# A change to a kernel

A Trainium2 kernel in raw Bass. Each change is traced through the code before it is run; then its result is given, and at the end why.

## The inputs

The reference program's inputs, by name, type and shape:

~~~text
x: float32 [32, 64, 256]
ctx_512: float32 [32, 1601, 64]
L0_xattn_Wq: float32 [256, 256]
L0_xattn_Wkv_expand: float32 [512, 64]
L0_xattn_Wout: float32 [256, 256]
L0_attn_Wq: float32 [256, 2048]
L0_attn_Wk: float32 [256, 512]
L0_attn_Wv: float32 [256, 512]
L0_attn_Wo: float32 [2048, 256]
L0_ffn_norm_w: float32 [256]
L0_ffn_w_gv: float32 [2048, 256]
L0_ffn_w_out: float32 [256, 1024]
~~~

## The kernel

This version passes the check below. Parts that the changes do not touch are left out, as marked.

~~~python
from contextlib import ExitStack
import numpy as np
import concourse.bass as bass
from concourse import mybir
F32 = mybir.dt.float32
F32R = mybir.dt.float32r
BF16 = mybir.dt.bfloat16
ALU = mybir.AluOpType
ACT = mybir.ActivationFunctionType
AX = mybir.AxisListType
ADD_ALL = bass.bass_isa.ReduceOp.add
P = 128
BATCH, SQ, D = 32, 64, 256
L = 64
ROWS = BATCH * SQ
TILES = ROWS // P
CT = 4
CHUNKS = TILES // CT
CR = CT * P
CB = CR // SQ
KD = D // P
XH, XD = 16, 16
OCT = 8
HQ = 4
XV = XD + 1
AH, AG, AD = 16, 4, 128
PAIRS = AH // 2
GH = AH // AG
FH = 4 * D
FK = FH // P
HALF = FH // 2
EPS = 1e-5
QB = 127.0
STEP, INV, WORTH = 0, 1, 2
ROUND = 1.5 * 2.0 ** 23
PIECE = 512
U = 4
UNITS = TILES // 2
LATE = 3 * CT // 2 - 2
SLOTS = 3 * CT
def build(nc, x, ctxT, x_wqT, x_wkT, x_wvT, x_woutT, a_wq, a_wk, a_wv, a_wo, f_norm, f_wgvT, f_woutT,
          c_ident, c_causal, c_cosq, c_cosk, out):
    es = ExitStack()
    with es:
        def sb(name, shape, dt=F32):
            return es.enter_context(nc.sbuf_tensor(name, shape, dt))
        def sem(name):
            return es.enter_context(nc.semaphore(name))
        xres = sb("xres", [P, TILES, D])
        ident = sb("ident", [P, P])
        ident_bf = sb("ident_bf", [P, P], BF16)
        causal = sb("causal", [P, SQ])
        causal_bf = sb("causal_bf", [P, OCT * SQ], BF16)
        cosq = sb("cosq", [P, SQ])
        cosk = sb("cosk", [P, SQ])
        power = sb("power", [P, 2 * CT])
        round_bias = sb("round_bias", [P, 1])
        unround_bias = sb("unround_bias", [P, 1])
        bn = sb("bn", [P, CT, 6])
        mv_c = sb("mv_c", [P, CT, 2])
        carrier = sb("carrier", [P, 4 + CHUNKS])
        mv = sb("mv", [P, TILES, 2])
        veps = sb("veps", [P, 4, TILES])
        rstd = sb("rstd", [P, 4, TILES])
        hn = sb("hn", [P, CT, D])
        hT_hi = sb("hT_hi", [P, KD, CR], F32R)
        hT_lo = sb("hT_lo", [P, KD, CR], F32R)
        stage = sb("stage", [P, 2, PIECE])
        wq_hi = sb("wq_hi", [P, KD, AH * AD], F32R)
        wq_lo = sb("wq_lo", [P, KD, AH * AD], F32R)
        wkv_hi = sb("wkv_hi", [P, 2, KD, AG * AD], F32R)
        wkv_lo = sb("wkv_lo", [P, 2, KD, AG * AD], F32R)
        wo_hi = sb("wo_hi", [P, AH, D], F32R)
        wo_lo = sb("wo_lo", [P, AH, D], F32R)
        wgv = sb("wgv", [P, KD, 2 * FH], BF16)
        wdown = sb("wdown", [P, FK, D], BF16)
        sc_sb = sb("sc_sb", [P, 2, 1024])
        pT_sb = sb("pT_sb", [P, 2, 1024])
        qT_sb = sb("qT_sb", [P, 1024])
        small = sb("small", [P, 8, 16])
        wabs = sb("wabs", [P, 2, CHUNKS])
        wtot = sb("wtot", [P, 2, CHUNKS])
        wmean = sb("wmean", [P, 2])
        wscale = sb("wscale", [P, 2])
        winv = sb("winv", [P, 2])
        with ExitStack() as p1:
            def sb1(name, shape, dt=F32):
                return p1.enter_context(nc.sbuf_tensor(name, shape, dt))
            xwq_hi = sb1("xwq_hi", [P, KD, D], F32R)
            xwq_lo = sb1("xwq_lo", [P, KD, D], F32R)
            xwk = sb1("xwk", [P, D])
            xwv = sb1("xwv", [P, D])
            ctx_c = sb1("ctx_c", [P, 2, CR])
            kbd = sb1("kbd", [P, CB, KD, HQ, SQ])
            kraw = sb1("kraw", [P, CB, KD, SQ])
            xwout = sb1("xwout", [P, KD, D])
            vbd = sb1("vbd", [P, CB, OCT, 2, XV])
            on_sb = sb1("on_sb", [P, 2, D])
            xoT = sb1("xoT", [P, KD, P])
        with ExitStack() as p2:
            def sb2(name, shape, dt=F32):
                return p2.enter_context(nc.sbuf_tensor(name, shape, dt))
            kT = sb2("kT", [P, AG, CR])
            v_sb = sb2("v_sb", [P, CT, AG * AD])
            oT_hi = sb2("oT_hi", [P, 2, GH, CR], F32R)
            oT_lo = sb2("oT_lo", [P, 2, GH, CR], F32R)
            norm_w = sb2("norm_w", [P, D])
            uT_sb = sb2("uT_sb", [P, SLOTS, D], BF16)
            rowx = sb2("rowx", [P, 3, TILES])
            rowf = sb2("rowf", [P, U, 4])
        with ExitStack() as p3:
            def sb3(name, shape, dt=F32):
                return p3.enter_context(nc.sbuf_tensor(name, shape, dt))
            silu = sb3("silu", [P, 2, HALF])
            hid = sb3("hid", [P, 2, FH])
            hidr = sb3("hidr", [P, 2, FH])
            hidT = sb3("hidT", [P, 2, FH], BF16)
        psum = es.enter_context(nc.psum_tensor("psum", [P, 8, 512], F32))
        s_x = [sem(f"x_loaded{i}") for i in range(CHUNKS)]
        s_wk = sem("cross_wk_loaded")
        s_ident = sem("identity_loaded")
        s_wq = sem("cross_wq_loaded")
        s_const = sem("constants_loaded")
        s_wv = sem("cross_wv_loaded")
        s_wout = sem("cross_wout_loaded")
        s_ctx = [sem(f"context_loaded{i}") for i in range(2)]
        s_x0 = sem("x_first_half_loaded")
        s_piece = [sem(f"piece_loaded{i}") for i in range(2)]
        s_pieceused = sem("piece_used")
        s_out = sem("output_stored")
        s_norm = sem("norm_weights_loaded")
        s_fpiece = sem("mlp_slice_loaded")
        s_power = sem("scalars_set")
        s_kzero = [sem(f"block_diagonal_k_zero{i}") for i in range(2)]
        s_vone = sem("block_diagonal_v_steps")
        s_set_dve = sem("vector_set_up")
        s_psplit = sem("pool_split_steps")
        s_abs = sem("mlp_weights_summed")
        s_tot = sem("mlp_weight_totals")
        s_scale = sem("mlp_weight_scales")
        s_pq = sem("pool_quantise_steps")
        s_stat = sem("stats_steps")
        s_mv = sem("row_stats_ready")
        s_rstd = sem("rstd_ready")
        s_stat0 = sem("first_half_stats_steps")
        s_mv0 = sem("first_half_row_stats_ready")
        s_rstd0 = sem("first_half_rstd_ready")
        p1_hT0 = sem("p1_first_half_rows_transposed")
        p1_hi0 = sem("p1_first_half_hT_hi_ready")
        p1_lo0 = sem("p1_first_half_hT_lo_ready")
        p1_q0 = sem("p1_first_half_q_projected")
        p1_qe0 = sem("p1_first_half_q_in_sbuf")
        p1_hn = sem("p1_rows_normalised")
        p1_hT = sem("p1_rows_transposed")
        p1_hi = sem("p1_hT_hi_ready")
        p1_lo = sem("p1_hT_lo_ready")
        p1_q = sem("p1_q_projected")
        p1_k = sem("p1_k_projected")
        p1_v = sem("p1_v_projected")
        p1_qe = sem("p1_q_in_sbuf")
        p1_ke = sem("p1_k_in_sbuf")
        p1_kbd = [sem(f"p1_block_diagonal_k_ready{i}") for i in range(2)]
        p1_ve = sem("p1_v_in_sbuf")
        p1_s = sem("p1_scores_ready")
        p1_mx = sem("p1_max_ready")
        p1_sh = sem("p1_scores_shifted")
        p1_p = sem("p1_probs_ready")
        p1_pT = sem("p1_probs_transposed")
        p1_pe = sem("p1_probsT_in_sbuf")
        p1_o = sem("p1_pv_ready")
        p1_rc = sem("p1_sum_inverted")
        p1_on = sem("p1_o_normalised")
        p1_oT = sem("p1_o_transposed")
        p1_oe = sem("p1_oT_in_sbuf")
        p1_y = sem("p1_y_projected")
        p1_x = sem("p1_residual_updated")
        p2_hn = sem("p2_rows_normalised")
        p2_hT = sem("p2_rows_transposed")
        p2_hi = sem("p2_hT_hi_ready")
        p2_lo = sem("p2_hT_lo_ready")
        p2_k = sem("p2_k_projected")
        p2_v = sem("p2_v_projected")
# ... lines 183 to 227 left out
        ln_sb = stage[:, 1, :].rearrange("p (i d) -> p i d", i=2)
        def bank(i, n=1):
            return psum[:, i:i + n, :].rearrange("p b n -> p (b n)")
        def f32(ap):
            return ap.bitcast(F32)
        w_slices = [wgv[:, 0, :].bitcast(F32)[:, 0:2 * PIECE],
                    wdown[:, :, :].rearrange("p k n -> p (k n)").bitcast(F32)[:, 0:PIECE]]
        x_d = x.rearrange("(t p) c -> p t c", p=P)
        out_d = out.rearrange("(t p) c -> p t c", p=P)
        def has(c, o):
            return not isinstance(c, int) or 0 <= c * CT + o < TILES
        def attended(c, i, first):
            if i < 2:
                return [] if first else [(c - 1, AG - 1, i % 2)]
            return [(c, i // 2 - 1, i % 2)]
        def o_rows(t, g, s, e):
            rows = t[:, g % 2, :, :].rearrange("p h (s t e q) -> p s e t h q", s=2, t=2, e=2)
            return rows[:, s, e, :, :, :]
        def projected(c, i, first):
            if i < 4 and first:
                return [], []
            b, g = (c - 1, AG - 2 + i // 2) if i < 4 else (c, i // 2 - 2)
            h = GH * g + 2 * (i % 2)
            return ([(b, h), (b, h + 1)], []) if i == 3 else ([(b, h)], [(b, h + 1)])
        def centred_at(d):
            return 3 * (d - LATE) - 2
        def rounded_at(d):
            return 3 * (d - LATE)
        def turned_at(d):
            return max(2, 3 * (d - LATE) + 1)
        def unit_banks(d):
            return 2 if d < LATE else 6
        def k_on_p(w):
            return w.rearrange("(k p) n -> p k n", p=P)
# ... lines 262 to 264 left out
        def cols(dram, sbuf_list, k, n0):
            return dram[:, k, n0:n0 + PIECE], [t[:, k, n0:n0 + PIECE] for t in sbuf_list]
        att_pieces = [cols(wq_d, (wq_hi, wq_lo), k, n) for k in range(KD) for n in range(0, AH * AD, PIECE)]
        att_pieces += [cols(d, (wkv_hi[:, i], wkv_lo[:, i]), k, 0)
                       for i, d in enumerate((wk_d, wv_d)) for k in range(KD)]
        N_Q_K_V = len(att_pieces)
        att_pieces += [(wo_d[:, h:h + 2, :],
                        [t[:, h:h + 2, :].rearrange("p h n -> p (h n)") for t in (wo_hi, wo_lo)])
                       for h in range(0, AH, 2)]
        mlp_pieces = [(*cols(gv_d, (wgv,), k, n), 0) for k in range(KD) for n in range(0, 2 * FH, PIECE)]
        mlp_pieces += [(fo_d[:, k:k + 2, :], [wdown[:, k:k + 2, :].rearrange("p k n -> p (k n)")], 1)
                       for k in range(0, FK, 2)]
        N_ATT, N_MLP = len(att_pieces), len(mlp_pieces)
        CHUNK_PIECES = N_ATT // CHUNKS
        def transpose(dst, src, idn):
            return nc.tensor.matmul(dst, src, idn, start=True, stop=True, is_transpose=True)
        block = es.enter_context(nc.Block())
        @block.sync
        def _(sp):
            def load_x(c):
                sp.dma_start(xres[:, c * CT:(c + 1) * CT, :],
                             x_d[:, c * CT:(c + 1) * CT, :]).then_inc(s_x[c], 16)
            def load_piece(i):
                if i >= 2:
                    sp.wait_ge(s_pieceused, i - 1)
                dst, src = stage[:, i % 2, :], (att_pieces + mlp_pieces)[i][0]
                if len(src.shape) == 3:
                    dst = dst.rearrange("p (k n) -> p k n", k=src.shape[1])
                sp.dma_start(dst, src).then_inc(s_piece[i % 2], 16)
            def spread_k(c, half):
                bs = slice(half * CB // 2, (half + 1) * CB // 2)
                for h in range(OCT):
                    rows = slice(h * XD, (h + 1) * XD)
                    sp.dma_start(kbd[rows, bs, :, h % HQ, :], kraw[rows, bs, :, :]).then_inc(p1_kbd[half], 16)
            sp.dma_start(xres[:, 0:2, :], x_d[:, 0:2, :]).then_inc(s_x0, 16)
            sp.dma_start(xwq_raw, k_on_p(x_wqT)).then_inc(s_wq, 16)
            sp.dma_start(xres[:, 2:CT, :], x_d[:, 2:CT, :]).then_inc(s_x[0], 16)
            load_x(1)
            load_piece(0)
            load_piece(1)
            sp.wait_ge(p1_ke, 1)
            for half in range(2):
                sp.wait_ge(s_kzero[half], 1)
                spread_k(0, half)
            for c in range(2, CHUNKS):
                load_x(c)
            for i in range(2, CHUNK_PIECES):
                load_piece(i)
            for c in range(1, CHUNKS):
                sp.wait_ge(p1_ke, c + 1)
                sp.wait_ge(p1_s, c * CT - 2)
                spread_k(c, 0)
                first = c * CHUNK_PIECES
                load_piece(first)
                load_piece(first + 1)
                sp.wait_ge(p1_s, c * CT)
                spread_k(c, 1)
                for i in range(first + 2, first + CHUNK_PIECES):
                    load_piece(i)
            for i in range(N_ATT, N_ATT + N_MLP):
                load_piece(i)
            sp.wait_ge(p1_x, TILES)
            sp.dma_start(norm_w[:, :], f_norm.to_broadcast([P, D])).then_inc(s_norm, 16)
            for it in range(TILES):
                sp.wait_ge(p3_y, it + 1)
                sp.dma_start(out_d[:, bass.ds(it, 1), :], xres[:, bass.ds(it, 1), :]).then_inc(s_out, 16)
            sp.wait_ge(s_out, 16 * TILES)
        @block.gpsimd
        def _(pool):
            for half in range(2):
                nc.gpsimd.memset(kbd[:, half * CB // 2:(half + 1) * CB // 2, :, :, :], 0.0).then_inc(s_kzero[half], 1)
            pool.wait_ge(s_power, 1)
            def inv_root(use, c, ready, n_uses=1):
                pool.wait_ge(s_mv, ready)
                sl = slice(c * CT, (c + 1) * CT)
                nc.gpsimd.tensor_tensor(rstd[:, use:use + n_uses, sl], veps[:, use:use + n_uses, sl],
                                        power[:, 0:n_uses * CT].rearrange("p (u t) -> p u t", u=n_uses),
                                        ALU.pow).then_inc(s_rstd, 1)
            def split(i):
                hi, lo = att_pieces[i][1]
                pool.wait_ge(s_piece[i % 2], 16 * (i // 2 + 1))
                nc.gpsimd.tensor_scalar(hi, stage[:, i % 2, :], 1.0, None, ALU.mult).then_inc(s_psplit, 1)
                pool.wait_ge(s_psplit, i + 1)
                nc.gpsimd.tensor_tensor(lo, stage[:, i % 2, :], f32(hi), ALU.subtract).then_inc(s_pieceused, 1)
            for half, (ready, done) in enumerate(((s_mv0, s_rstd0), (s_mv, s_rstd))):
                pool.wait_ge(ready, 1)
                two = slice(2 * half, 2 * half + 2)
                nc.gpsimd.tensor_tensor(rstd[:, 0, two], veps[:, 0, two], power[:, 0:2], ALU.pow).then_inc(done, 1)
            for c in range(CHUNKS):
                for i in range(CHUNK_PIECES):
                    split(c * CHUNK_PIECES + i)
                    if i == 1 and c + 1 < CHUNKS:
                        inv_root(0, c + 1, max(2 * c, 1) + 1)
                    if i == 3 and c > 0:
                        inv_root(1, c - 1, 2 * c + 1 + (c + 1 < CHUNKS))
            pool.wait_ge(s_abs, 2 * CHUNKS)
            nc.gpsimd.partition_all_reduce(wtot[:, :, :].rearrange("p w c -> p (w c)"),
                                           wabs[:, :, :].rearrange("p w c -> p (w c)"),
                                           P, ADD_ALL).then_inc(s_tot, 1)
            pool.wait_ge(s_tot, 1)
            pool.wait_ge(p1_s, TILES)
            inv_root(1, CHUNKS - 1, 2 * CHUNKS)
            pool.wait_ge(s_scale, 1)
            for i, (src, (dst,), which) in enumerate(mlp_pieces):
                n, b = N_ATT + i, (N_ATT + i) % 2
                pool.wait_ge(s_piece[b], 16 * (n // 2 + 1))
                st = stage[:, b, :]
                nc.gpsimd.tensor_scalar(st, st, winv[:, which:which + 1], 1.0,
                                        ALU.mult, ALU.min).then_inc(s_pq, 1)
                pool.wait_ge(s_pq, 2 * i + 1)
                nc.gpsimd.tensor_scalar(st, st, -1.0, ROUND, ALU.max, ALU.add).then_inc(s_pq, 1)
                pool.wait_ge(s_pq, 2 * i + 2)
                nc.gpsimd.tensor_scalar(dst, st, -ROUND, None, ALU.add).then_inc(s_pieceused, 1)
            pool.wait_ge(s_norm, 16)
            for t in range(TILES):
                i = t % 2
                if t % CT == 0:
                    inv_root(2, t // CT, 2 * CHUNKS + t // CT + 1, n_uses=2)
                pool.wait_ge(p3_n, t + 1)
                nc.gpsimd.tensor_tensor(u_sb[:, i, :], u_sb[:, i, :], norm_w[:, :],
                                        ALU.mult).then_inc(p3_u, 1)
                nc.gpsimd.tensor_scalar(ln_sb[:, i, :], xres[:, t, :], mv[:, t, 0:1], rstd[:, 2, t:t + 1],
                                        ALU.subtract, ALU.mult).then_inc(p3_r, 1)
                pool.wait_ge(p3_r, 2 * t + 1)
                nc.gpsimd.tensor_tensor(xres[:, t, :], xres[:, t, :], ln_sb[:, i, :],
                                        ALU.add).then_inc(p3_r, 1)
        @block.scalar
        def _(act):
            def load_ctx(c):
                for r in range(2):
                    act.dma_start(ctx_c[r * L:(r + 1) * L, c % 2, :], ctxT[:, c * CR:(c + 1) * CR]).then_inc(s_ctx[c % 2], 16)
# ... lines 396 to 410 left out
            def k_front(c, banks=2):
                act.wait_ge(p1_k, c + 1)
                nc.scalar.copy(kraw[:, :, :, :].rearrange("p b m k -> p m b k"),
                               bank(banks, 2).rearrange("p (m b k) -> p m b k", m=KD, b=CB)).then_inc(p1_ke, 1)
            def v_front(c, banks=2):
                act.wait_ge(p1_v, c + 1)
# ... lines 417 to 426 left out
            def h_front(c):
                act.wait_ge(p1_hT, c + 1)
                nc.scalar.copy(hT_hi[:, :, :], bank(2, 2)).then_inc(p1_hi, 1)
            def h_front_2(c, banks=0):
                act.wait_ge(p2_hT, c + 1)
                nc.scalar.copy(hT_hi[:, :, :], bank(banks, 2)).then_inc(p2_hi, 1)
            def q_front(c):
                act.wait_ge(p1_q, c + 1)
                nc.scalar.mul(qT_sb[:, :], bank(2, 2), XD ** -0.5).then_inc(p1_qe, 1)
            def evacuate_probs(c, o):
                act.wait_ge(p1_pT, c * CT + o + 1)
                nc.scalar.copy(pT_sb[:, o % 2, :], bank(4, 2)).then_inc(p1_pe, 1)
            def evacuate_oT(c, o):
                act.wait_ge(p1_oT, c * CT + o + 1)
                nc.scalar.copy(xoT[:, :, :], psum[:, 7, D:2 * D]).then_inc(p1_oe, 1)
# ... lines 442 to 475 left out
            def first_h(half, turned, done):
                rows = slice(half * 2 * P, (half + 1) * 2 * P)
                act.wait_ge(turned, 1)
                nc.scalar.copy(hT_hi[:, :, rows], bank(2 + half).rearrange("p (k r) -> p k r", k=KD)).then_inc(done, 1)
            def first_q(half, projected, done):
                rows = slice(half * 2 * P, (half + 1) * 2 * P)
                act.wait_ge(projected, 1)
                nc.scalar.mul(qT1[:, :, rows], bank(6 + half).rearrange("p (m r) -> p m r", m=KD),
                              XD ** -0.5).then_inc(done, 1)
            k_front(0, banks=0)
# ... lines 486 to 489 left out
            first_q(1, p1_q, p1_qe)
            phase_1(0, True)
            for it in range(1, CHUNKS - 1):
                phase_1(it, True)
            phase_1(CHUNKS - 1, False)
            evacuate_probs(CHUNKS - 1, CT - 1)
            evacuate_oT(CHUNKS - 1, CT - 2)
            evacuate_oT(CHUNKS - 1, CT - 1)
            def v_front(c, j):
                act.wait_ge(p2_v, c * CT + j + 1)
                nc.scalar.copy(v_sb[:, j, :], bank(j % 2)).then_inc(p2_ve, 1)
            def evacuate_o(c, g, s, e):
                act.wait_ge(p2_o, (c * AG + g) * 2 + s + 1)
                nc.scalar.copy(o_rows(oT_hi, g, s, e),
                               bank(4 + e).rearrange("p (t h q) -> p t h q", t=2, h=GH)).then_inc(p2_oh, 1)
            def evacuate_yT(c):
                act.wait_ge(p2_y, c + 1)
                nc.scalar.copy(yT_sb[:, :, :], bank(6, 2)).then_inc(p2_ye, 1)
            def round_unit(d):
                act.wait_ge(p3_rf, 3 * d + 2)
# ... lines 510 to 517 left out
            def evacuate_unit(d):
                act.wait_ge(p3_qT, d + 1)
                t = 2 * d % SLOTS
                if 2 * d >= SLOTS:
                    act.wait_ge(p3_gv, 2 * (t + 2))
                nc.scalar.activation(uT_sb[:, t:t + 2, :], bank(unit_banks(d)), ACT.Identity,
                                     bias=unround_bias[:, 0:1]).then_inc(p3_qe, 1)
            def gate(t, h):
                act.wait_ge(p3_gv, 2 * t + h + 1)
                if t >= 1:
                    act.wait_ge(p3_h, 2 * t + h - 1)
                nc.scalar.activation(silu[:, h, :], bank(2 * h), ACT.Silu,
                                     scale=rowx[:, WORTH, t:t + 1]).then_inc(p3_sg, 1)
            def round_hidden(t):
                act.wait_ge(p3_f, 3 * t + 2)
                if t >= 2:
                    act.wait_ge(p3_hT, t - 1)
                nc.scalar.activation(hidr[:, t % 2, :], hid[:, t % 2, :], ACT.Identity,
                                     bias=round_bias[:, 0:1],
                                     scale=rowf[:, t % U, INV:INV + 1]).then_inc(p3_t2, 1)
            def evacuate_hiddenT(t):
                act.wait_ge(p3_hT, t + 1)
                if t >= 2:
                    act.wait_ge(p3_o, t - 1)
                nc.scalar.activation(hidT[:, t % 2, :], bank(4, 2), ACT.Identity,
                                     bias=unround_bias[:, 0:1]).then_inc(p3_he, 1)
            def phase_3(part):
                for j in part:
                    if j >= 1:
                        round_hidden(j - 1)
                    if j + 1 < TILES:
                        gate(j + 1, 0)
                    if j >= 1:
                        evacuate_hiddenT(j - 1)
                    if j + 1 < TILES:
                        gate(j + 1, 1)
                    for d in range(LATE, UNITS):
                        if j == turned_at(d):
                            evacuate_unit(d)
                    for d in range(LATE + 1, UNITS):
                        if j == rounded_at(d):
                            round_unit(d)
            def phase_2(c, first, more):
                for i in range(PAIRS):
                    for b, g, s in attended(c, i, first):
                        evacuate_o(b, g, s, 0)
                        evacuate_o(b, g, s, 1)
                    act.wait_ge(p2_sh, c * PAIRS + i + 1)
                    nc.scalar.activation(s2_sb, s2_sb, ACT.Exp).then_inc(p2_e, 1)
                    if i == 3 and not first:
                        evacuate_yT(c - 1)
                    if i == PAIRS - 1 and not first:
                        round_unit(2 * c - 2)
                    if i == 0 and c >= 2:
                        evacuate_unit(2 * c - 4)
                    if i == 1 and c >= 2:
                        round_unit(2 * c - 3)
                    if i == 2 and c >= 2:
                        evacuate_unit(2 * c - 3)
                    act.wait_ge(p2_pT, c * PAIRS + i + 1)
                    nc.scalar.copy(pT2[:, i // 2 % 2, :, (i % 2) * P:(i % 2 + 1) * P],
                                   bank(2).rearrange("p (t n) -> p t n", t=CT)
                                   ).then_inc(p2_pe, 1)
                    if i < 2:
                        v_front(c, 2 * i)
                        v_front(c, 2 * i + 1)
                    if i == PAIRS - 2 and more:
                        h_front_2(c + 1)
            phase_2(0, True, True)
            for it in range(1, CHUNKS - 1):
                phase_2(it, False, True)
            phase_2(CHUNKS - 1, False, False)
            for j in range(CT):
                evacuate_o(CHUNKS - 1, AG - 1, j // 2, j % 2)
            nc.scalar.preload_act_table(ACT.Silu)
            phase_3([-1, 0])
            round_hidden(0)
            evacuate_yT(CHUNKS - 1)
            gate(2, 0)
            evacuate_hiddenT(0)
            gate(2, 1)
            phase_3(range(2, TILES + 1))
        @block.vector
        def _(dve):
            nc.vector.memset(round_bias[:, :], ROUND)
            nc.vector.memset(unround_bias[:, :], -ROUND)
            nc.vector.memset(power[:, :], -0.5).then_inc(s_power, 1)
            nc.vector.memset(vbd[:, :, :, :, :], 0.0).then_inc(s_vone, 1)
            dve.wait_ge(s_vone, 1)
            nc.vector.memset(vbd[0:SQ, :, :, 0, XD:XV], 1.0)
            nc.vector.memset(vbd[SQ:P, :, :, 1, XD:XV], 1.0).then_inc(s_vone, 1)
            def chunk_stats(use, first, n):
                for j in range(CT):
                    nc.vector.bn_stats(bn[:, j, :], xres[:, first + j, :]).then_inc(s_stat, 1)
                dve.wait_ge(s_stat, n * 2 * CT + CT)
                nc.vector.memset(carrier[:, 0:1], 0.0)
                for j in range(CT):
                    nc.vector.bn_aggr(mv_c[:, j, :], bn[:, j, :]).then_inc(s_stat, 1)
                dve.wait_ge(s_stat, (n + 1) * 2 * CT)
                nc.vector.tensor_scalar(veps[:, use, bass.ds(first, CT)], mv_c[:, :, 1],
                                        1.0, EPS, ALU.mult, ALU.add)
                if use == 2:
                    nc.vector.tensor_scalar(veps[:, 3, bass.ds(first, CT)], mv_c[:, :, 1],
                                            1.0 + EPS, EPS * EPS, ALU.mult, ALU.add)
                nc.vector.tensor_scalar(mv[:, bass.ds(first, CT), :], mv_c[:, :, :],
                                        1.0, None, ALU.mult).then_inc(s_mv, 1)
            def normalise(use, it, done):
                for j in range(CT):
                    nc.vector.tensor_scalar(hn[:, j, :], xres[:, it * CT + j, :],
                                            mv[:, it * CT + j, 0:1], rstd[:, use, bass.ds(it * CT + j, 1)],
                                            ALU.subtract, ALU.mult).then_inc(done, 1)
            def per_head(ap, n):
                return ap.unsqueeze(2).to_broadcast([P, ap.shape[1], n])
            def low_half(hi_ready, lo_ready, banks, c):
                dve.wait_ge(hi_ready, c + 1)
                nc.vector.tensor_tensor(hT_lo[:, :, :].rearrange("p k r -> p (k r)"), bank(banks, 2),
                                        f32(hT_hi[:, :, :]).rearrange("p k r -> p (k r)"),
                                        ALU.subtract).then_inc(lo_ready, 1)
            def normalise_o(c, o):
                n, i = c * CT + o, o % 2
                pv = psum[:, 6, 0:XH * XV].rearrange("p (h v) -> p h v", h=XH)
                dve.wait_ge(p1_o, n + 1)
                nc.vector.reciprocal(small[:, 2 + i, :], pv[:, :, XD]).then_inc(p1_rc, 1)
                dve.wait_ge(p1_rc, n + 1)
                nc.vector.tensor_tensor(on_sb[:, i, :].rearrange("p (h v) -> p h v", h=XH),
                                        pv[:, :, 0:XD], per_head(small[:, 2 + i, :], XD),
                                        ALU.mult).then_inc(p1_on, 1)
            def add_cross(c, o):
                n = c * CT + o
                dve.wait_ge(p1_y, n + 1)
                nc.vector.tensor_tensor(xres[:, n, :], xres[:, n, :], psum[:, 7, 0:D],
                                        ALU.add).then_inc(p1_x, 1)
            def new_rows_stats(c, n):
                dve.wait_ge(p1_x, c * CT + CT)
                nc.vector.memset(carrier[:, 1:2], 0.0)
                chunk_stats(1, c * CT, n)
            def per_batch(cos):
                return cos[:, :].unsqueeze(1).to_broadcast([P, CB, SQ])
            def evacuate_k(c, g, banks=0):
                dve.wait_ge(p2_k, c * AG + g + 1)
                nc.vector.tensor_tensor(kT[:, g, :].rearrange("p (b k) -> p b k", b=CB),
                                        bank(banks + g % 2).rearrange("p (b k) -> p b k", b=CB),
                                        per_batch(cosk), ALU.mult).then_inc(p2_ke, 1)
            def evacuate_q(c, h):
                dve.wait_ge(p2_q, c * AH + h + 1)
                nc.vector.tensor_tensor(qT2[:, h % 2, :, :],
                                        bank(h % 2).rearrange("p (b k) -> p b k", b=CB),
                                        per_batch(cosq), ALU.mult).then_inc(p2_qe, 1)
            def phase_1(c, more):
                first = not has(c, -1)
                for j in range(CT):
                    n, i = c * CT + j, j % 2
                    s = sc_sb[:, i, :].rearrange("p (h k) -> p h k", h=XH)
                    ps = bank(0, 2).rearrange("p (h k) -> p h k", h=XH)
                    dve.wait_ge(p1_s, n + 1)
                    nc.vector.tensor_reduce(small[:, i, :], ps, AX.X, ALU.max).then_inc(p1_mx, 1)
# ... lines 674 to 710 left out
            def first_normalise(half, ready):
                dve.wait_ge(ready, 1)
                for j in (2 * half, 2 * half + 1):
                    nc.vector.tensor_scalar(hn[:, j, :], xres[:, j, :], mv[:, j, 0:1], rstd[:, 0, j:j + 1],
                                            ALU.subtract, ALU.mult).then_inc(p1_hn, 1)
            def first_low(half, hi_ready, lo_ready):
                rows = slice(half * 2 * P, (half + 1) * 2 * P)
                dve.wait_ge(hi_ready, 1)
                nc.vector.tensor_tensor(hT_lo[:, :, rows], bank(2 + half).rearrange("p (k r) -> p k r", k=KD),
                                        f32(hT_hi[:, :, rows]), ALU.subtract).then_inc(lo_ready, 1)
            first_stats(0, s_x0, s_stat0, s_mv0)
# ... lines 722 to 734 left out
            nc.vector.tensor_copy(causal_bf[:, :].rearrange("p (h k) -> p h k", h=OCT),
                                  causal[:, :].unsqueeze(1).to_broadcast([P, OCT, SQ])).then_inc(s_set_dve, 1)
            phase_1(0, True)
            for it in range(1, CHUNKS - 1):
                phase_1(it, True)
            phase_1(CHUNKS - 1, False)
            evacuate_q(0, 0)
# ... lines 742 to 744 left out
            def o_low(c, g, s, e):
                dve.wait_ge(p2_oh, (c * AG + g) * CT + 2 * s + e + 1)
                nc.vector.tensor_tensor(o_rows(oT_lo, g, s, e),
                                        bank(4 + e).rearrange("p (t h q) -> p t h q", t=2, h=GH),
                                        f32(o_rows(oT_hi, g, s, e)), ALU.subtract).then_inc(p2_ol, 1)
            def weight_scales():
# ... lines 751 to 759 left out
            def update_residual(c):
                dve.wait_ge(p2_yt, c + 1)
                for j in range(CT):
                    n = c * CT + j
                    nc.vector.tensor_tensor(xres[:, n, :], xres[:, n, :],
                                            psum[:, 6 + j // 2, (j % 2) * D:(j % 2 + 1) * D],
                                            ALU.add).then_inc(p2_x, 1)
            def mlp_stats(c):
                dve.wait_ge(p2_x, c * CT + CT)
                nc.vector.memset(carrier[:, 2:3], 0.0)
                chunk_stats(2, c * CT, c + 2 * CHUNKS)
# ... lines 771 to 779 left out
            def unit_factors(d):
                two = slice(2 * d, 2 * d + 2)
                for i in range(2):
                    dve.wait_ge(p3_u, 2 * d + i + 1)
                    nc.vector.tensor_reduce(rowx[:, STEP, 2 * d + i:2 * d + i + 1], u_sb[:, i, :],
                                            AX.X, ALU.max, apply_absolute_value=True).then_inc(p3_um, 1)
                dve.wait_ge(p3_um, 2 * d + 2)
                nc.vector.tensor_scalar(rowx[:, STEP, two], rowx[:, STEP, two], 1e-5, 1.0 / QB,
# ... lines 788 to 792 left out
            def hidden(t, h):
# ... lines 794 to 796 left out
                hs = slice(h * HALF, (h + 1) * HALF)
                nc.vector.scalar_tensor_tensor(hid[:, t % 2, hs], bank(2 * h + 1), rowx[:, WORTH, t:t + 1],
                                               silu[:, h, :], ALU.mult, ALU.mult).then_inc(p3_h, 1)
            def hidden_max(t):
                dve.wait_ge(p3_h, 2 * t + 2)
                nc.vector.tensor_reduce(rowf[:, t % U, STEP:STEP + 1], hid[:, t % 2, :],
                                        AX.X, ALU.max, apply_absolute_value=True).then_inc(p3_hm, 1)
            def hidden_factors(t):
                f = rowf[:, t % U, :]
# ... lines 806 to 812 left out
            def finish(t):
                dve.wait_ge(p3_o, t + 1)
                dve.wait_ge(p3_r, 2 * t + 2)
                dve.wait_ge(p3_f, 3 * t + 3)
                nc.vector.scalar_tensor_tensor(xres[:, t, :], psum[:, 7, 0:D], rowf[:, t % U, WORTH:WORTH + 1],
                                               xres[:, t, :], ALU.mult, ALU.add).then_inc(p3_y, 1)
            def phase_3(part):
                for j in part:
                    if j < TILES:
                        hidden(j, 0)
                        hidden(j, 1)
                        hidden_max(j)
                    if j >= 2:
                        finish(j - 2)
                    if j < TILES:
                        hidden_factors(j)
                    for d in range(LATE + 2, UNITS):
                        if j == centred_at(d):
                            centre_unit(d)
                        if j == centred_at(d) + 1:
                            unit_factors(d)
            def phase_2(c, first, more):
                sc = s2_sb.rearrange("p (b k) -> p b k", b=CB)
                ps = bank(3).rearrange("p (b k) -> p b k", b=CB)
                for i in range(PAIRS):
                    n = c * PAIRS + i
# ... lines 839 to 874 left out
                        evacuate_k(c, 2)
                    elif i == PAIRS - 1 and more:
                        evacuate_k(c + 1, 1)
                    if i == 3 and not first:
                        update_residual(c - 1)
                    if i == 4 and not first:
                        mlp_stats(c - 1)
                    if i == 0 and c >= 2:
                        unit_factors(2 * c - 3)
                    if first and i == 0:
                        new_rows_stats(CHUNKS - 1, 2 * CHUNKS - 1)
                    if first and i == 3:
                        weight_scales()
                    if more and i == PAIRS - 3:
                        if first:
                            dve.wait_ge(s_rstd, 2 * CHUNKS)
                        normalise(1, c + 1, p2_hn)
                    if i == PAIRS - 3 and not first:
                        centre_unit(2 * c - 2)
                    if i == PAIRS - 2 and not first:
                        unit_factors(2 * c - 2)
                    if more and i == PAIRS - 2:
                        low_half(p2_hi, p2_lo, 0, c + 1)
                    if more and i == PAIRS - 1:
                        evacuate_k(c + 1, 2)
                        evacuate_k(c + 1, 3)
                        evacuate_q(c + 1, 0)
                        evacuate_q(c + 1, 1)
                    if i == PAIRS - 1 and not first:
                        centre_unit(2 * c - 1)
            phase_2(0, True, True)
            for it in range(1, CHUNKS - 1):
                phase_2(it, False, True)
            phase_2(CHUNKS - 1, False, False)
            for j in range(CT):
                o_low(CHUNKS - 1, AG - 1, j // 2, j % 2)
            phase_3([0])
            unit_factors(LATE + 1)
            phase_3([1])
            update_residual(CHUNKS - 1)
            mlp_stats(CHUNKS - 1)
            phase_3(range(2, TILES + 2))
        @block.tensor
        def _(pe):
            def three_passes(dst, w_hi, w_lo, m_hi, m_lo, k, nk=KD):
                nc.tensor.matmul(dst, w_hi, m_hi, start=k == 0, stop=False)
                nc.tensor.matmul(dst, w_lo, m_hi, start=False, stop=False)
                return nc.tensor.matmul(dst, w_hi, m_lo, start=False, stop=k == nk - 1)
            def transpose_rows(c, banks, normalised, done):
                for j in range(CT):
                    pe.wait_ge(normalised, c * CT + j + 1)
                    for k in range(KD):
                        last = transpose(psum[:, banks + k, j * P:(j + 1) * P], hn[:, j, k * P:(k + 1) * P],
                                         ident[:, :])
                last.then_inc(done, 1)
            def k_front(c, banks=2):
                pe.wait_ge(s_ctx[c % 2], (c // 2 + 1) * 16 * 2)
                for m in range(KD):
                    rows = slice(m * L, (m + 1) * L)
                    last = nc.tensor.matmul(bank(banks + m), xwk[rows, m * P:(m + 1) * P], ctx_c[rows, c % 2, :],
                                            start=True, stop=True)
                last.then_inc(p1_k, 1)
            def v_front(c, banks=2):
                w_par = xwv[:, :].rearrange("p (g e v) -> p e g v", e=2, v=XD)
                for q in range(CB // 2):
                    for r in range(2):
                        b, rows = r * (CB // 2) + q, slice(r * L, (r + 1) * L)
                        for e in range(2):
                            last = nc.tensor.matmul(
                                psum[e * SQ:(e + 1) * SQ, banks + r, q * P:(q + 1) * P],
                                ctx_c[rows, c % 2, b * SQ:(b + 1) * SQ], w_par[rows, e, :, :], start=True, stop=True,
                                skip_group_check=True)
                last.then_inc(p1_v, 1)
            def q_front(c):
                pe.wait_ge(p1_lo, c + 1)
                for m in range(KD):
                    ms = slice(m * P, (m + 1) * P)
                    for k in range(KD):
                        last = three_passes(bank(2 + m), xwq_hi[:, k, ms], xwq_lo[:, k, ms],
                                            hT_hi[:, k, :], hT_lo[:, k, :], k)
                last.then_inc(p1_q, 1)
            def transpose_probs(c, o):
                n = c * CT + o
                pe.wait_ge(p1_p, n + 1)
                if has(c, o - 1):
                    pe.wait_ge(p1_pe, n)
                else:
                    pe.wait_ge(p1_ve, 1)
                for g in range(OCT):
                    last = transpose(psum[:, 4 + g // 4, (g % 4) * P:(g % 4 + 1) * P],
                                     sc_sb[:, o % 2, g * P:(g + 1) * P], ident[:, :])
                last.then_inc(p1_pT, 1)
            def attend(c, o):
                n = c * CT + o
                pe.wait_ge(p1_pe, n + 1)
                if o == 0:
                    pe.wait_ge(p1_ve, c + 1)
                if has(c, o - 1):
                    pe.wait_ge(p1_on, n)
                for g in range(OCT):
                    for e in range(2):
                        last = nc.tensor.matmul(
                            psum[e * SQ:(e + 1) * SQ, 6, g * 2 * XV:(g + 1) * 2 * XV],
                            pT_sb[:, o % 2, g * P + e * SQ:g * P + (e + 1) * SQ],
                            vbd[:, 2 * (o % CT) + e, g, :, :].rearrange("p e v -> p (e v)"),
                            start=True, stop=True, skip_group_check=True)
                last.then_inc(p1_o, 1)
            def transpose_o(c, o):
                n = c * CT + o
                pe.wait_ge(p1_on, n + 1)
                if has(c, o - 1):
                    pe.wait_ge(p1_x, n)
                for k in range(KD):
                    last = transpose(psum[:, 7, D + k * P:D + (k + 1) * P],
                                     on_sb[:, o % 2, k * P:(k + 1) * P], ident[:, :])
                last.then_inc(p1_oT, 1)
            def project(c, o):
                pe.wait_ge(p1_oe, c * CT + o + 1)
                for k in range(KD):
                    last = nc.tensor.matmul(psum[:, 7, 0:D], xoT[:, k, :], xwout[:, k, :],
                                            start=k == 0, stop=k == KD - 1)
                last.then_inc(p1_y, 1)
            def k_front_2(c, g, banks=0):
# ... lines 998 to 1004 left out
                for k in range(KD):
                    last = three_passes(bank(banks + g % 2), wkv_hi[:, 0, k, gs], wkv_lo[:, 0, k, gs],
                                        hT_hi[:, k, :], hT_lo[:, k, :], k)
                last.then_inc(p2_k, 1)
            def v_front_2(c, j):
                pe.wait_ge(p2_qe, c * AH + j + 3)
                rs = slice(j * P, (j + 1) * P)
                for k in range(KD):
                    last = three_passes(bank(j % 2), hT_hi[:, k, rs], hT_lo[:, k, rs],
                                        wkv_hi[:, 1, k, :], wkv_lo[:, 1, k, :], k)
                last.then_inc(p2_v, 1)
            def project_q(c, h):
                if h < 2 and c == 0:
                    pe.wait_ge(p1_sh, TILES)
                elif h < 2 or (c == 0 and h in (8, 9)):
                    pe.wait_ge(p2_ke, c * AG + h % 8 + 3)
                elif 4 <= h < 8:
                    pe.wait_ge(p2_ve, c * CT + h - 3)
                else:
                    pe.wait_ge(p2_qe, c * AH + h - 1)
                hs = slice(h * AD, (h + 1) * AD)
                for k in range(KD):
                    last = three_passes(bank(h % 2), wq_hi[:, k, hs], wq_lo[:, k, hs],
                                        hT_hi[:, k, :], hT_lo[:, k, :], k)
                last.then_inc(p2_q, 1)
            def phase_1(c, more):
                for j in range(CT):
                    n = c * CT + j
                    if j == 0 and c == 0:
                        pe.wait_ge(p1_qe0, 1)
                    elif j == 0 or (j == 2 and c == 0):
                        pe.wait_ge(p1_qe, c + 1)
                    if j % 2 == 0:
                        pe.wait_ge(p1_kbd[j // 2], (c + 1) * OCT * 16)
                    if has(c, j - 1):
                        pe.wait_ge(p1_sh, n)
                    for r in range(2):
                        rows = slice(r * SQ, (r + 1) * SQ)
                        for e in range(2):
                            nc.tensor.matmul(psum[e * SQ:(e + 1) * SQ, r, :], ident_bf[rows, rows], causal_bf[rows, :],
                                             start=True, stop=False, skip_group_check=True)
                    for m in range(KD):
                        for r in range(2):
                            rows = slice(r * SQ, (r + 1) * SQ)
                            for e in range(2):
                                b = 2 * j + e
                                last = nc.tensor.matmul(
                                    psum[e * SQ:(e + 1) * SQ, r, m * HQ * SQ:(m + 1) * HQ * SQ],
                                    qT1[rows, m, b * SQ:(b + 1) * SQ],
                                    kbd[rows, b, m, :, :].rearrange("p h k -> p (h k)"), start=False, stop=True,
                                    skip_group_check=True)
                    last.then_inc(p1_s, 1)
                    if has(c, j - 2):
                        transpose_o(c, j - 2)
                    if has(c, j - 1):
                        transpose_probs(c, j - 1)
                    if j == 0 and has(c, -1):
                        v_front(c)
                    if j == 1 and more:
                        pe.wait_ge(p1_ve, c + 1)
                        k_front(c + 1)
                    if j == 2 and more:
                        pe.wait_ge(p1_ke, c + 2)
                        transpose_rows(c + 1, 2, p1_hn, p1_hT)
                    if j == 3 and more:
                        q_front(c + 1)
                    if j == 1 and not more:
                        pe.wait_ge(p1_ve, c + 1)
                        transpose_rows(0, 2, p2_hn, p2_hT)
                    if j >= 2 and not more:
                        if j == 2:
                            pe.wait_ge(s_pieceused, N_Q_K_V)
                        k_front_2(0, j - 2, banks=2)
                    if has(c, j - 1):
                        attend(c, j - 1)
                    if has(c, j - 2):
                        project(c, j - 2)
            pe.wait_ge(s_wk, 16 * 2)
            k_front(0, banks=0)
            def first_rows(half, done):
                for j in (2 * half, 2 * half + 1):
                    pe.wait_ge(p1_hn, j + 1)
                    for k in range(KD):
                        last = transpose(psum[:, 2 + half, k * 2 * P + (j % 2) * P:k * 2 * P + (j % 2 + 1) * P],
                                         hn[:, j, k * P:(k + 1) * P], ident[:, :])
                last.then_inc(done, 1)
            def first_q(half, ready, done):
                rows = slice(half * 2 * P, (half + 1) * 2 * P)
                pe.wait_ge(ready, 1)
                for m in range(KD):
                    ms = slice(m * P, (m + 1) * P)
                    for k in range(KD):
                        last = three_passes(psum[:, 6 + half, m * 2 * P:(m + 1) * 2 * P], xwq_hi[:, k, ms],
                                            xwq_lo[:, k, ms], hT_hi[:, k, rows], hT_lo[:, k, rows], k)
                last.then_inc(done, 1)
            pe.wait_ge(s_ident, 16)
            first_rows(0, p1_hT0)
            first_rows(1, p1_hT)
            pe.wait_ge(s_wv, 16 * 2 * KD)
            v_front(0, banks=4)
            pe.wait_ge(s_set_dve, 2)
            first_q(0, p1_lo0, p1_q0)
            first_q(1, p1_lo, p1_q)
            pe.wait_ge(s_set_dve, 3)
            pe.wait_ge(s_wout, 16 * KD)
            pe.wait_ge(s_vone, 2)
            phase_1(0, True)
            for it in range(1, CHUNKS - 1):
                phase_1(it, True)
            phase_1(CHUNKS - 1, False)
            transpose_probs(CHUNKS - 1, CT - 1)
            transpose_o(CHUNKS - 1, CT - 2)
            project_q(0, 0)
            attend(CHUNKS - 1, CT - 1)
            project(CHUNKS - 1, CT - 2)
            project_q(0, 1)
            transpose_o(CHUNKS - 1, CT - 1)
            def weight_v(c, g, s):
                pe.wait_ge(p2_pe, c * PAIRS + 2 * g + 2)
                if g == 0 and s == 0:
                    pe.wait_ge(p2_ve, c * CT + CT)
                if s >= 1 or g >= 1:
                    pe.wait_ge(p2_ol, (c * AG + g) * CT + 2 * s)
                for t in (2 * s, 2 * s + 1):
                    for e in range(2):
                        rows = slice(e * SQ, (e + 1) * SQ)
                        last = nc.tensor.matmul(psum[:, 4 + e, (t % 2) * 2 * P:(t % 2 + 1) * 2 * P],
                                                v_sb[rows, t, g * AD:(g + 1) * AD], pT2[rows, g % 2, t, :],
                                                start=True, stop=True, skip_group_check=True)
                last.then_inc(p2_o, 1)
            def project_o(c, h):
                g = h // GH
                pe.wait_ge(p2_ol, (c * AG + g) * CT + CT)
                for m in range(KD):
                    ms = slice(m * P, (m + 1) * P)
                    last = three_passes(bank(6 + m), wo_hi[:, h, ms], wo_lo[:, h, ms],
                                        oT_hi[:, g % 2, h % GH, :], oT_lo[:, g % 2, h % GH, :], h, AH)
                if h == AH - 1:
                    last.then_inc(p2_y, 1)
            def transpose_y(c):
                pe.wait_ge(p2_ye, c + 1)
                for j in range(CT):
                    for m in range(KD):
                        last = transpose(psum[:, 6 + j // 2, (j % 2) * D + m * P:(j % 2) * D + (m + 1) * P],
                                         yT_sb[:, m, j * P:(j + 1) * P], ident[:, :])
                last.then_inc(p2_yt, 1)
            def turn_unit(d):
                pe.wait_ge(p3_t, 2 * d + 2)
                if d > LATE:
                    pe.wait_ge(p3_qe, d)
                elif d < LATE:
                    pe.wait_ge(p2_pe, (d // 2 + 2) * PAIRS + 2 * (d % 2))
# ... lines 1157 to 1161 left out
            def gate_value(t, h):
# ... lines 1163 to 1166 left out
                for b, c0 in ((2 * h, FH), (2 * h + 1, 0)):
                    c0 += h * HALF
                    for k in range(KD):
                        last = nc.tensor.matmul(bank(b), uT_sb[:, t % SLOTS, k * P:(k + 1) * P],
                                                wgv[:, k, c0:c0 + HALF],
                                                start=k == 0, stop=k == KD - 1)
# ... lines 1173 to 1181 left out
            def down(t):
# ... lines 1183 to 1187 left out
                for k in range(FK):
                    last = nc.tensor.matmul(psum[:, 7, 0:D], hidT[:, t % 2, k * P:(k + 1) * P],
                                            wdown[:, k, :], start=k == 0, stop=k == FK - 1)
                last.then_inc(p3_o, 1)
            def phase_3(part):
                for j in part:
                    if j >= 2:
                        down(j - 2)
                    if j + 1 < TILES:
                        gate_value(j + 1, 0)
                    if 1 <= j <= TILES:
                        transpose_hidden(j - 1)
                    if j + 1 < TILES:
                        gate_value(j + 1, 1)
                    for d in range(LATE, UNITS):
                        if j == turned_at(d):
                            turn_unit(d)
            def phase_2(c, first, more):
                for i in range(PAIRS):
# ... lines 1207 to 1213 left out
                    for b in range(CB):
                        for e in range(2):
                            last = nc.tensor.matmul(
                                psum[e * SQ:(e + 1) * SQ, 3, b * SQ:(b + 1) * SQ],
                                qT2[:, e, b, :], kT[:, i // 2, b * SQ:(b + 1) * SQ], start=True, stop=True,
                                skip_group_check=True)
                    last.then_inc(p2_s, 1)
                    if first and i == 0:
# ... lines 1222 to 1279 left out
                    if i == PAIRS - 2 and more:
                        pe.wait_ge(p2_qe, c * AH + AH)
                        transpose_rows(c + 1, 0, p2_hn, p2_hT)
            phase_2(0, True, True)
            for it in range(1, CHUNKS - 1):
                phase_2(it, False, True)
            phase_2(CHUNKS - 1, False, False)
            c, g, h = CHUNKS - 1, AG - 1, GH * (AG - 2)
# ... lines 1288 to 1314 left out
def kernel(x, ctx_512, L0_xattn_Wq, L0_xattn_Wkv_expand, L0_xattn_Wout, L0_attn_Wq, L0_attn_Wk, L0_attn_Wv,
# ... lines 1316 to 1337 left out
    args = [nc.dram_tensor(k, v.shape, F32, kind="ExternalInput").ap() for k, v in arrays.items()]
    out = nc.dram_tensor("out", (ROWS, D), F32, kind="ExternalOutput").ap()
# ... lines 1340 to 1343 left out
~~~

## The check

Each version is built for the chip and then run in the instruction-level simulator with its race detector on. The run must end, and the outputs must be finite and agree with the reference within bounds. A version can fail by a data race, a semaphore race, a deadlock, NaN or inf, wrong values, a read of memory that it has not written, or a refusal by the build. The simulator fills memory that was never written with NaN and refuses most reads of bytes that still belong to an earlier tile.

## Change 1, to the kernel above

~~~diff
--- before.py
+++ after.py
@@ -54,6 +54,7 @@
         cosq = sb("cosq", [P, SQ])
         cosk = sb("cosk", [P, SQ])
         power = sb("power", [P, 2 * CT])
+        spare = sb("spare", [P, PIECE], BF16)
         round_bias = sb("round_bias", [P, 1])
         unround_bias = sb("unround_bias", [P, 1])
         bn = sb("bn", [P, CT, 6])
@@ -131,6 +132,7 @@
         s_norm = sem("norm_weights_loaded")
         s_fpiece = sem("mlp_slice_loaded")
         s_power = sem("scalars_set")
+        s_spare = sem("spare_tile_set")
         s_kzero = [sem(f"block_diagonal_k_zero{i}") for i in range(2)]
         s_vone = sem("block_diagonal_v_steps")
         s_set_dve = sem("vector_set_up")
@@ -599,6 +601,7 @@
             phase_3(range(2, TILES + 1))
         @block.vector
         def _(dve):
+            nc.vector.memset(spare[:, :], 0.0).then_inc(s_spare, 1)
             nc.vector.memset(round_bias[:, :], ROUND)
             nc.vector.memset(unround_bias[:, :], -ROUND)
             nc.vector.memset(power[:, :], -0.5).then_inc(s_power, 1)
@@ -920,6 +923,9 @@
                 nc.tensor.matmul(dst, w_hi, m_hi, start=k == 0, stop=False)
                 nc.tensor.matmul(dst, w_lo, m_hi, start=False, stop=False)
                 return nc.tensor.matmul(dst, w_hi, m_lo, start=False, stop=k == nk - 1)
+            def spare_products(n, i=7):
+                for _ in range(n):
+                    nc.tensor.matmul(bank(i), spare[:, 0:P], spare[:, :], start=True, stop=True)
             def transpose_rows(c, banks, normalised, done):
                 for j in range(CT):
                     pe.wait_ge(normalised, c * CT + j + 1)
@@ -1054,6 +1060,8 @@
                                     kbd[rows, b, m, :, :].rearrange("p h k -> p (h k)"), start=False, stop=True,
                                     skip_group_check=True)
                     last.then_inc(p1_s, 1)
+                    if c == 0 and j == 0:
+                        spare_products(10, 3)
                     if has(c, j - 2):
                         transpose_o(c, j - 2)
                     if has(c, j - 1):
@@ -1079,6 +1087,8 @@
                         attend(c, j - 1)
                     if has(c, j - 2):
                         project(c, j - 2)
+            pe.wait_ge(s_spare, 1)
+            spare_products(20)
             pe.wait_ge(s_wk, 16 * 2)
             k_front(0, banks=0)
             def first_rows(half, done):
@@ -1105,6 +1115,7 @@
             pe.wait_ge(s_set_dve, 2)
             first_q(0, p1_lo0, p1_q0)
             first_q(1, p1_lo, p1_q)
+            spare_products(7, 2)
             pe.wait_ge(s_set_dve, 3)
             pe.wait_ge(s_wout, 16 * KD)
             pe.wait_ge(s_vone, 2)
~~~

### Trace

1. The hunks in order.
 - `spare`: new SBUF tensor [128, 512] BF16 in the outer stack, 1024 bytes per partition.
 - `s_spare`: new semaphore.
 - Vector: `memset(spare, 0.0)` with +1 on `s_spare`, placed first.
 - Tensor: helper `spare_products(n, i=7)`, full-bank matmuls into bank i.
 - `phase_1`: 10 products into bank 3 when c=0, j=0.
 - Tensor start: wait `s_spare` >= 1, then 20 products into bank 7.
 - After `first_q(1, ...)`: 7 products into bank 2.

2. Space. The outer tensors come to 16384 (xres) + 2560 (ident to cosk) + 840 (small stats and biases) + 12288 (hn, hT) + 4096 (stage) + 32768 (wq) + 16384 (wkv) + 32768 (wo) + 12288 (wgv, wdown) + 20480 (sc, pT, qT) + 600 = 151456 bytes. The phase stacks are p1 44544, p2 8192+8192+32768+1024+6144+256 = 56576, and p3 24576. Each closes before the next opens, so the peak is 151456 + 56576 = 208032. Adding 1024 gives 209056 against about 208 KiB. That leaves about 3,800 bytes, more than rounding of the few small tensors would take. The printed allocations fit.

3. Is `spare` overlaid by p1, p2 or p3? It is entered on `es` before them and held to the end. Its only writer is the memset, and every read follows `pe.wait_ge(s_spare, 1)`. The reads in `phase_1` are later in the same PE stream. The memset has no wait ahead of it, so 0 becomes 1 unconditionally. There is one increment and one waiter, so neither deadlock nor a semaphore race arises here.

4. Operands. `spare[:, 0:P]` is a 128x128 stationary BF16 operand, and `spare[:, :]` is a 128x512 moving one. Output `bank(i)` is [128, 512] F32, exactly 2 KiB, one bank. Both inputs are the same dtype in SBUF. The Vector write of BF16 goes to SBUF, so the 4-byte PSUM write rule is not involved. The product is 0.

5. Bank 7, 20 products at the start. The next printed PE writer is `first_q(1, ...)`, into `psum[:, 6 + 1, ...]`, with `start=k == 0` for each m. Does stale zero data or a set bit matter? The m=0 group starts with a clear, and m=1 clears again after m=0 is finished. The Scalar read of bank 7 waits for `p1_q` >= 1, attached to the last of those matmuls. The Trainium skill's PSUM page says matmul writes land in issue order, so the spare writes precede them. `k_front(0, banks=0)` uses banks 0 and 1 only.

6. Bank 2, 7 products. Earlier contents: `first_rows(0, p1_hT0)` wrote it. Could Scalar or Vector still be reading? Scalar's `first_h` copies `bank(2 + half)` and increments `done`; Vector's `first_low` waits for that increment, reads the bank, and increments `lo_ready`. PE's `first_q(0, p1_lo0, p1_q0)` waits for `p1_lo0` >= 1 before the spare products, covering both readers through the chain. Some calls are in left-out lines, but names and the definitions agree. The default i=7 would have hit the bank Scalar reads after `p1_q`; the call passes 2, so that collision does not arise.

7. Bank 3, 10 products at c=0, j=0. It was filled by `first_rows(1, p1_hT)`, and `first_q(1, p1_lo, p1_q)` waits for `p1_lo` >= 1, which follows Vector's read, itself after Scalar's. Next in j=0: `has(0, -2)`, `has(0, -1)` are false, so no transpose, attend or project. At j=1, `k_front(1)` writes banks 2 and 3 with `start=True, stop=True`, and Scalar's read waits for `p1_k` >= 2. The first context use, `v_front(0, banks=4)`, is in banks 4 and 5. Nothing live is overwritten in bank 3.

8. Accumulation bits. Scores for j=0 accumulate in banks 0 and 1; the Vector reduce reads those after `p1_s`. The `start=True` of the spare matmuls clears only banks 7, 2 and 3. Are any groups open there? The transposes and first q products in them are closed at those points, or not yet begun.

9. Middle and last trips. At c=1 to 3, and j=1 to 3, the condition is false and the stream is unchanged. `last.then_inc(p1_s, 1)` stands before the insertion, so its count and its matmul are the same; `spare_products` does not rebind `last`. No SP or Pool count moves.

10. Weighing. The riskiest new access is the write of bank 2 after `first_q`, with Scalar and Vector as former readers; `pe.wait_ge(ready, 1)` on `p1_lo0` closes it, and the same wait on `p1_lo` closes bank 3. Space closes by about 3,800 bytes. The left-out setup lines remain the residual doubt. The forecast is a pass with unchanged values.

Verdict before the run: it passes the check (chance of passing: 95 in 100).

### Result

The version passed the check. It also gave the right result on a Trainium2 chip.

## Why change 1 passed

A near version failed with a data race:

~~~text
PsumBankConflict: PSUM bank conflict (core 0): Activation READ(psum) and the earlier PE WRITE(psum) both use PSUM bank 4, partitions 0-31, and nothing orders them: the earlier instruction is PE instruction #77 and engine Activation is only synchronized with PE instructions through #58.
Prior Instruction I-2753 :  PE Matmult out=[dt.float32@psum_set+2048:[[4096, 128], [1, 512]]] in=[dt.bfloat16@spare_set:[[512, 128], [1, 512]], dt.bfloat16@spare_set:[[512, 128], [1, 128]]] start_tensor_calc=True stop_tensor_calc=True tile_size=(128, 128) tile_position=(0, 0) 
[cut]
~~~

From that version to this one:

~~~diff
--- before.py
+++ after.py
@@ -1062,5 +1062,5 @@
                     last.then_inc(p1_s, 1)
                     if c == 0 and j == 0:
-                        spare_products(10, 5)
+                        spare_products(10, 3)
                     if has(c, j - 2):
                         transpose_o(c, j - 2)
@@ -1116,5 +1116,5 @@
             first_q(0, p1_lo0, p1_q0)
             first_q(1, p1_lo, p1_q)
-            spare_products(7, 4)
+            spare_products(7, 2)
             pe.wait_ge(s_set_dve, 3)
             pe.wait_ge(s_wout, 16 * KD)
~~~

The easiest break is the seven extra products after `first_q(1, p1_lo, p1_q)`. They write a whole PSUM bank, so every earlier reader of it must be done. Bank 2 was filled by `first_rows(0, p1_hT0)` and read by Scalar's `first_h` and then Vector's `first_low`, whose `.then_inc(lo_ready, 1)` comes last. `first_q` begins with `pe.wait_ge(ready, 1)`. The call with `p1_lo0` clears bank 2 of readers, and the call with `p1_lo` does the same for bank 3, which the ten products overwrite. Before bank 3 is used again, `k_front(1)` rewrites it with `start=True`.

The near version passed 4 instead of 2. Bank 4 then held the result of `v_front(0, banks=4)`, and the wait that shows its evacuation, `pe.wait_ge(p1_ve, 1)`, stands later, in `transpose_probs`. The message names a Scalar read and a PE write from `spare` in bank 4 with nothing ordering them. Its output offset, 2048 elements, is 4 x 512, so the writer is one of those seven products. Bank 5 with ten products had the same gap in the code, but the message does not report it.

The rule comes from the code and the message. The Trainium skill's PSUM page adds that colliding engines on one bank and quadrant raise an error on the chip.

The trace in hindsight. The forecast was right. Step 6 decided it, with step 7 for bank 3: both follow Scalar's read, Vector's read and the increment to the PE wait.

Step 7 is false in a side remark: "The first context use, `v_front(0, banks=4)`". The first is `k_front(0, banks=0)`, which reads `ctx_c` earlier in the PE stream and writes banks 0 and 1. The bank 3 argument does not need it.

The sums in step 2 recount correctly: 151456, 44544, 56576, 24576 and 209056 bytes. The result settles its doubt about space. Step 6 rested partly on left-out Scalar and Vector calls, and step 10 kept that as a doubt; the simulator's pass and the right result on the chip bear the reading out.

To carry over. When filler matmuls are added that write a PSUM bank, list the last readers of that bank and find a wait already passed on the tensor queue that covers them, and check that whatever the bank holds is not read later. A bank whose evacuation wait stands further down the queue is not free.
